# A change to a kernel

A Trainium2 kernel in Tile. Each change is traced through the code before it is run; then its result is given, and at the end why.

## The inputs

From the reference program:

~~~python
kernel_name = 'mk_conv_preact_d4_conv_nchw128_c5f77c'
~~~

The reference program's inputs, by name, type and shape:

~~~text
x: float32 [8, 128, 56, 56]
L0_conv_W_qkv: float32 [128, 384]
L0_conv_b_qkv: float32 [384]
L0_conv_lepe_w: float32 [128, 1, 3, 3]
L0_conv_lepe_b: float32 [128]
L0_conv_W_o: float32 [128, 128]
L0_conv_b_o: float32 [128]
L1_conv_gamma: float32 [128]
L1_conv_beta: float32 [128]
L1_conv_w_in: float32 [256, 128]
L1_conv_b_in: float32 [256]
L1_conv_w_ih: float32 [512, 256]
L1_conv_b_ih: float32 [512]
L1_conv_w_hh: float32 [512, 512]
L1_conv_b_hh: float32 [512]
L1_conv_w_out: float32 [128, 512]
L1_conv_b_out: float32 [128]
L2_conv_w3: float32 [128, 128, 3, 3]
L2_conv_w1: float32 [128, 128]
L2_conv_b: float32 [128, 128]
L3_conv_w1: float32 [128, 128, 3, 3]
L3_conv_w2: float32 [128, 128, 3, 3]
L3_conv_gamma1: float32 [128]
L3_conv_beta1: float32 [128]
L3_conv_mean1: float32 [128]
L3_conv_var1: float32 [128]
L3_conv_gamma2: float32 [128]
L3_conv_beta2: float32 [128]
L3_conv_mean2: float32 [128]
L3_conv_var2: float32 [128]
~~~

## The kernel

This version passes the check below. Parts that the changes do not touch are left out, as marked.

~~~python
import itertools
from contextlib import ExitStack
import numpy as np
import concourse.bass as bass
import concourse.tile as tile
from concourse import mybir
from concourse._compat import with_exitstack
F32 = mybir.dt.float32
I32 = mybir.dt.int32
U32 = mybir.dt.uint32
AF = mybir.ActivationFunctionType
ALU = mybir.AluOpType
AX = mybir.AxisListType
PSUM = bass.MemoryType.PSUM
P = 128
B = 8
HW = 56
NPX = HW * HW
NW = 7
WS = 8
NWIN = NW * NW
WPX = WS * WS
BLK = NW * WPX
NBLK = NPX // BLK
# ... lines 25 to 27 left out
KI, KH = RIN // P, RH // P
PW = HW + 2
EPS = 1e-5
NCH = 17
TC = 186
LEAD = NCH * TC - NPX
WARM = 56
CL = P // 4
VECTORS = (("gamma", 1), ("beta", 1), ("b_in", KI), ("b_ih", KH), ("b_hh", KH), ("b_out", 1))
SEAM = 4e-6
@with_exitstack
def conv_stack_kernel(ctx: ExitStack, tc: tile.TileContext, a: dict, out: bass.AP):
    nc = tc.nc
    const = ctx.enter_context(tc.tile_pool(name="const", bufs=1))
    xpool = ctx.enter_context(tc.tile_pool(name="x", bufs=1))
    small = ctx.enter_context(tc.tile_pool(name="small", bufs=2))
    dram = ctx.enter_context(tc.tile_pool(name="dram", bufs=1, space=bass.MemoryType.DRAM))
    X = xpool.tile([P, B, NPX], F32, name="X")
    xkeep = dram.tile([B, P, NPX], F32, name="xkeep")
    def load_const(name, shape, pool=None):
# ... lines 48 to 50 left out
    def load_x(b, lo, hi, engine):
        cols = slice(lo * BLK, hi * BLK)
        engine.dma_start(X[:, b, cols], a["x"][b][:, cols])
    for lo, hi in ((0, 2), (2, 4), (4, 6), (6, 7)):
# ... lines 55 to 58 left out
    root = const.tile([P, 1], F32, name="root")
# ... lines 60 to 62 left out
    def inv_std(var, n, name):
        sd = small.tile([P, n], F32, name=f"sd_{name}", tag=f"sd{n}")
        nc.scalar.activation(sd, var, AF.Sqrt, bias=eps)
# ... lines 66 to 68 left out
    def channel_stats(b, mv, name):
        st = small.tile([P, NBLK, 6], F32, name=f"st_{name}", tag="st")
        for i in range(NBLK):
            nc.vector.bn_stats(st[:, i, :], X[:, b, i * BLK : (i + 1) * BLK])
        nc.vector.bn_aggr(mv, st.rearrange("p i s -> p (i s)"))
    def group_stats(mean, var, n, psum, tag, name):
        pm = psum.tile([P, n], F32, name=f"pm_{name}", tag=tag)
        nc.tensor.matmul(pm, gavg, mean, start=True, stop=True)
        gm = small.tile([P, n], F32, name=f"gm_{name}", tag=f"gm{n}")
# ... lines 78 to 86 left out
    def group_norm(b, psum, tag, name, mv=None):
        if mv is None:
            mv = small.tile([P, 2], F32, name=f"mv_{name}", tag="mv")
            channel_stats(b, mv, name)
        gm, _, pv = group_stats(mv[:, 0:1], mv[:, 1:2], 1, psum, tag, name)
        _, r = inv_std(pv, 1, name)
        return gm, r
    keep = ctx.enter_context(tc.tile_pool(name="keep", bufs=1))
    broken = keep.tile([1, 1], I32, name="broken")
    held = keep.tile([P, KH * (NCH - 1) * B // 16], F32, name="held")
    between = ExitStack()
    samp = between.enter_context(tc.tile_pool(name="samp", bufs=2))
    with ExitStack() as l0:
# ... lines 100 to 119 left out
        for lo, hi in ((0, 4), (4, 7)):
# ... lines 121 to 140 left out
        qs, ks, selrs, v3s, lepes, os_, st1, norms = {}, {}, {}, {}, {}, {}, {}, {}
        later, tails = [], []
        def fill(pe, end=None, scalar=False):
# ... lines 144 to 154 left out
        def measure(b):
            st = norms[b] = {}
            mv = small.tile([P, 2], F32, name=f"mv0_{b}", tag="mv0", bufs=3)
            stt = small.tile([P, NBLK, 6], F32, name=f"st0_{b}", tag="st0", bufs=3)
            def stats(i):
                nc.vector.bn_stats(stt[:, i, :], X[:, b, i * BLK : (i + 1) * BLK])
                if i == NBLK - 1:
                    nc.vector.bn_aggr(mv, stt.rearrange("p i s -> p (i s)"))
            def mean_mm():
                st["pm"] = psum([P, 1], f"pm0_{b}")
                nc.tensor.matmul(st["pm"], gavg, mv[:, 0:1], start=True, stop=True)
            def mean_end():
                st["gm"] = small.tile([P, 1], F32, name=f"gm0_{b}", tag="gm0", bufs=4)
                nc.vector.tensor_copy(st["gm"], st["pm"])
                d = small.tile([P, 1], F32, name=f"d0_{b}", tag="d0")
                nc.vector.tensor_sub(d, mv[:, 0:1], st["gm"])
                st["e"] = small.tile([P, 1], F32, name=f"e0_{b}", tag="e0")
                nc.vector.tensor_mul(st["e"], d, d)
                nc.vector.tensor_add(st["e"], st["e"], mv[:, 1:2])
            def var_mm():
                st["pv"] = psum([P, 1], f"pv0_{b}")
                nc.tensor.matmul(st["pv"], gavg, st["e"], start=True, stop=True)
            def first_root():
                sd = small.tile([P, 1], F32, name="sd0", tag="sd1")
# ... lines 179 to 181 left out
                st["off"] = small.tile([P, 1], F32, name="off", tag="off", bufs=1)
                nc.vector.tensor_scalar(st["off"], st["gm"], st["r"], -1.0, ALU.mult, ALU.mult)
# ... lines 184 to 197 left out
        def preparation(b):
            st = norms.pop(b)
            xm = samp.tile([P, NWIN], F32, name=f"xm_{b}", tag="xm", bufs=1)
            first = samp.tile([P, NWIN, WPX], F32, name="vp_first", tag="kT") if b == 0 else None
# ... lines 202 to 209 left out
                    nc.vector.tensor_scalar(dst, src, st["gm"], st["r"], ALU.subtract, ALU.mult)
            def sums(i):
                wins = slice(i * NW, (i + 1) * NW)
                nc.vector.tensor_reduce(xm[:, wins], xw[:, wins, :], AX.X, ALU.add)
            def normal(i):
                normalise(i)
                sums(i)
# ... lines 217 to 266 left out
                    nc.tensor.matmul(st["pw"][:, s], wqkv[:, s * P : (s + 1) * P], xm, start=True, stop=True)
# ... lines 268 to 271 left out
                    nc.vector.tensor_scalar(t, st["pw"][:, s], mul, bias, ALU.mult, ALU.add)
# ... lines 273 to 297 left out
        def queries(b, i):
# ... lines 299 to 302 left out
            def end():
# ... lines 304 to 309 left out
        def neighbours(b, i):
            t = strip.tile([3 * CL, 4, (WS + 2) * PW], F32, name=f"v3_{b}_{i}", tag="v3", bufs=1)
            flat = vimg[b % 2].rearrange("(g c) u v -> c g (u v)", c=CL)
# ... lines 313 to 318 left out
        def depthwise(b, i):
            st = {}
            def mm():
                rows = v3s.pop((b, i)).rearrange("p g (u v) -> p g u v", v=PW)
# ... lines 323 to 329 left out
            def end():
# ... lines 331 to 340 left out
        def project(b, i):
            st, cols = {}, slice(i * BLK, (i + 1) * BLK)
            def mm():
                st["py"] = ps_p.tile([P, BLK], F32, name=f"py_{b}_{i}", tag="pp")
# ... lines 345 to 347 left out
            def end():
                nc.vector.scalar_tensor_tensor(X[:, b, cols], st["py"], bo, X[:, b, cols], ALU.add, ALU.add)
                later.append(lambda: nc.gpsimd.dma_start(xkeep[b][:, cols], X[:, b, cols]))
                tails.append(stats)
            def stats():
                if i == 0:
                    st1[b] = small.tile([P, NBLK, 6], F32, name=f"st1_{b}", tag="st1")
                nc.vector.bn_stats(st1[b][:, i, :], X[:, b, cols])
                if i == NW - 1:
                    nc.vector.bn_aggr(mv1[:, b, :], st1[b].rearrange("p i s -> p (i s)"))
# ... lines 358 to 474 left out
        END, FIRST = B * NWIN // 2, -2
        LIGHT, ONE, LONG = range(3)
        MANY = 11
# ... lines 478 to 482 left out
        def job(ready, due, get, scalar=False, size=ONE, name=None, behind=()):
# ... lines 484 to 488 left out
        ET = mybir.EngineType
        order = l0.enter_context(ExitStack())
        order.enter_context(tc.manual_schedule(engines={ET.PE, ET.Activation, ET.DVE, ET.Pool}))
# ... lines 492 to 499 left out
        stats, mean, var = made[measure, 0] = measure(0)
# ... lines 501 to 507 left out
        _, keys, image, pixels, means, route, normalise, sums = made[preparation, 0] = preparation(0)
# ... lines 509 to 527 left out
        def second():
# ... lines 529 to 544 left out
        for b in range(1, B):
            at = [FIRST + 1] * NBLK if b == 1 else [pair_of(b - 2, 0) + i for i in range(NBLK)]
# ... lines 547 to 554 left out
            at = [pair_of(b - 1, i * NW) - 6 for i in range(NBLK)]
            if b == 1:
                at = [max(t, 2 + 2 * i) for i, t in enumerate(at)]
# ... lines 558 to 569 left out
        for p in range(FIRST, END + 6):
# ... lines 571 to 573 left out
            one = next((t for t in ready if not t[4]), None)
            if long:
                one, two = one if len(ready) > MANY else None, long
            else:
                two = next((t for t in ready if t is not one), None)
# ... lines 579 to 630 left out
        for p in range(FIRST, END + 6):
            now, then = 0 <= p < END, 0 <= p + 1 < END
            one, two, light = (t and t[3]() for t in plan[p])
# ... lines 634 to 664 left out
        for _ in range(n):
            nc.tensor.matmul(t, gavg, gavg, start=True, stop=True)
    with ExitStack() as l1:
        c1 = l1.enter_context(tc.tile_pool(name="c1", bufs=1))
        pre = ExitStack()
        ps_1 = pre.enter_context(tc.tile_pool(name="ps_1", bufs=1, space=PSUM))
        whh, wih, win_t, wout = weights
        at = np.cumsum([0] + [n for _, n in VECTORS])
        gamma, beta, bin_, bih, bhh, bout = (vecs[:, lo:hi] for lo, hi in zip(at, at[1:]))
        borders = pre.enter_context(ExitStack())
        borders.enter_context(tc.manual_schedule(engines={mybir.EngineType.PE}))
# ... lines 676 to 684 left out
        gm, d, pv = group_stats(mean, var, B, ps_1, "pa", "l1")
        warm(14, ps_1, "pa")
        sd, r = inv_std(pv, B, "l1")
# ... lines 688 to 700 left out
        vb = c1.tile([P, 1], F32, name="vb1")
# ... lines 702 to 710 left out
        row = fast.enter_context(tc.tile_pool(name="row", bufs=2))
        ps_r = fast.enter_context(tc.tile_pool(name="ps_r", bufs=2, space=PSUM))
        ps_a = fast.enter_context(tc.tile_pool(name="ps_a", bufs=2, space=PSUM))
        def pieces(t):
            c = 0 if t >= LEAD else 1
            at = c * TC + t - LEAD
# ... lines 717 to 720 left out
        tiles = [rest[:, :, lo:hi] for lo, hi in zip(cuts, cuts[1:])]
        tiles.insert(-1, own_[:, : cuts[-2] - LEAD])
        tiles.append(own_[:, cuts[-2] - LEAD :])
        def stats(j):
            nc.vector.bn_stats(st2[:, j, :], tiles[j])
# ... lines 726 to 731 left out
        def prepare(s):
            xn = row.tile([P, 2, NCH, B], F32, name=f"xn_{s}", tag="xn")
            engine = nc.gpsimd if s else nc.vector
            for t in range(2):
                c, src = pieces(pixel(s) + t)
                if c:
                    nc.gpsimd.memset(xn[:, t, :c], 0.0)
                nc.gpsimd.tensor_tensor(
                    xn[:, t, c:], src,
                    ctr.rearrange("p (o b) -> p o b", o=1).broadcast_to((P, NCH - c, B)), ALU.subtract,
                )
                engine.tensor_tensor(
                    xn[:, t, c:], xn[:, t, c:],
                    scl.rearrange("p (o b) -> p o b", o=1).broadcast_to((P, NCH - c, B)), ALU.mult,
                )
            inp = row.tile([P, KI, 2, NCH, B], F32, name=f"inp_{s}", tag="inp")
            for m in range(KI):
                pi = ps_a.tile([P, 2, NCH, B], F32, name=f"pi_{s}_{m}", tag="pi")
                nc.tensor.matmul(pi, win_t[:, m * P : (m + 1) * P], xn, start=True, stop=True)
                th = row.tile([P, 2, NCH, B], F32, name=f"th_{s}_{m}", tag="th")
                nc.scalar.activation(th, pi, AF.Tanh, bias=bine[:, m : m + 1])
                nc.vector.scalar_tensor_tensor(
                    inp[:, m], pi, bine[:, m : m + 1], th, ALU.add, ALU.subtract,
                )
            return inp
# ... lines 757 to 760 left out
        def step(s, x, prev, hs, between=None):
            ps = [ps_r.tile([P, 2, NCH, B], F32, name=f"ps_{s}_{f}", tag=f"ps{f}") for f in range(2)]
            fresh = known(s) is None
# ... lines 764 to 777 left out
            if s < WARM:
                g = row.tile([P, KH, NCH, B], F32, name=f"gk_{s}", tag="gk", bufs=4)
                for m in range(KH):
                    nc.vector.tensor_scalar(g[:, m], ps[m // 2][:, m % 2], bg[:, m : m + 1], None, ALU.add)
# ... lines 782 to 785 left out
            for f in range(2):
                if prev:
                    mm(f, (2, 3), True)
                if fresh:
                    for i in range(2):
                        m = 2 * f + i
                        nc.scalar.activation(hs[f][:, s % 2, i], ps[f][:, i], AF.Tanh, bias=bg[:, m : m + 1])
                else:
                    v = row.tile([P, 2, NCH, B], F32, name=f"v_{s}_{f}", tag=f"v{f}")
                    nc.vector.tensor_tensor(v, ps[f], x[:, 2 * f : 2 * f + 2], ALU.add)
                    nc.scalar.activation(hs[f][:, s % 2], v, AF.Tanh)
        def outputs(s, hs):
            po = ps_a.tile([P, 2, NCH, B], F32, name=f"po_{s}", tag="po")
            def part(ks):
                for k in ks:
                    nc.tensor.matmul(po, wout[:, k, :], hs[k // 2][:, :, k % 2], start=(k == 0), stop=(k == KH - 1))
            def end():
                part((2, 3))
                for t in range(2):
                    c, dst = pieces(pixel(s) + t)
                    nc.vector.scalar_tensor_tensor(dst, po[:, t, c:], bout, dst, ALU.add, ALU.add)
            return [lambda: part((0, 1)), end]
        with tc.manual_schedule(engines={mybir.EngineType.PE}):
            END = WARM + TC
            x, prev, todo = prepare(0), None, []
            done = cuts[1:-1]
            for s in range(0, END, 2):
                hs = [row.tile([P, 2, 2, NCH, B], F32, name=f"hs{f}_{s}", tag=f"hs{f}", bufs=3) for f in range(2)]
                for t in range(2):
                    if known(s) is not None:
                        x = recall(s + t)
                    if todo:
                        todo.pop(0)()
                    step(s + t, x, hs if t else prev, hs)
                    if t == 0 and s + 2 < END and known(s + 2) is None:
                        nxt = prepare(s + 2)
# ... lines 822 to 824 left out
                if done and s >= WARM and pixel(s) > done[0] + 1:
                    stats(len(cuts) - 2 - len(done))
                    if len(done) == 1:
                        stats(len(cuts) - 2)
                    done.pop(0)
                x, prev = nxt, hs
                if s >= WARM:
                    todo = outputs(s, hs)
                if s + 2 == WARM:
                    first = [row.tile([P, 2, 2, NCH, B], F32, name=f"first{f}", tag=f"hs{f}", bufs=3) for f in range(2)]
                    for f in range(2):
                        nc.vector.tensor_copy(first[f][:, 1, :, 1:, :], hs[f][:, 1, :, : NCH - 1, :])
                        nc.gpsimd.memset(first[f][:, 1, :, 0, :], 0.0)
                        nc.gpsimd.tensor_copy(seam[:, 2 * f : 2 * f + 2], hs[f][:, 1, :, : NCH - 1, :])
                    prev = first
# ... lines 840 to 842 left out
            for j in range(len(tiles) - 2, len(tiles)):
                stats(j)
# ... lines 845 to 851 left out
        while part.shape[1] > held.shape[1]:
            half = part.shape[1] // 2
            out_ = part[:, :half] if half > held.shape[1] else held
            nc.gpsimd.tensor_tensor(out_, part[:, :half], part[:, half:], ALU.mult)
            part = out_
        nc.scalar.activation(root, prev[1][:, 1, 1, 0, 0:1], AF.Sqrt, bias=eps, scale=0.0)
        fast.close()
    between.close()
    def convolutions(held=None):
        with ExitStack() as l2:
            c2 = l2.enter_context(tc.tile_pool(name="c2", bufs=1))
            few = l2.enter_context(tc.tile_pool(name="few", bufs=2))
            ps_g = l2.enter_context(tc.tile_pool(name="ps_g", bufs=2, space=PSUM))
            def padded(pool, name, shape):
                p = pool.tile(shape, F32, name=name, tag=name)
                if len(shape) == 3:
                    nc.gpsimd.memset(p[:, 0:PW:PW - 1, :], 0.0)
                    nc.gpsimd.memset(p[:, :, 0:PW:PW - 1], 0.0)
                else:
                    nc.gpsimd.memset(p[:, :, 0:PW:PW - 1, :], 0.0)
                return p
            pad3 = padded(c2, "pad3", [P, PW, PW])
            p2 = ExitStack()
            pool2 = p2.enter_context(tc.tile_pool(name="pool2", bufs=1))
            ps_c = p2.enter_context(tc.tile_pool(name="ps_c", bufs=4, space=PSUM))
            pads = [pad3, padded(pool2, "pad2", [P, PW, PW])]
            g3 = pool2.tile([3 * CL, 4, PW * PW], F32, name="g3")
# ... lines 879 to 883 left out
            nc.sync.dma_start(m1, a["m1"])
            bmat = pool2.tile([P, P], F32, name="bmat")
            nc.sync.dma_start(bmat, a["L2_conv_b"])
            bsum = few.tile([P, 1], F32, name="bsum")
            bnv = few.tile([P, 2, 4], F32, name="bnv")
            for k in range(2):
                for v, n in enumerate(("gamma", "beta", "mean", "var")):
                    nc.sync.dma_start(
                        bnv[:, k, v : v + 1], a[f"L3_conv_{n}{k + 1}"].rearrange("(p o) -> p o", o=1)
                    )
            bns = few.tile([P, 2, 2], F32, name="bns")
            bn = [(bns[:, k, 0:1], bns[:, k, 1:2]) for k in range(2)]
            rows3 = g3.rearrange("p r (u v) -> p r u v", v=PW)
            CH = (0, 10, 18, 34, 50, PW)
            class Norm:
                def __init__(self, b, name, st=None):
                    self.b, self.name = b, name
                    self.mv = few.tile([P, 2], F32, name=f"mv_{name}", tag="mv2", bufs=3)
                    self.st = few.tile([P, NBLK, 6], F32, name=f"st_{name}", tag="st2") if st is None else st
                    self.known = st is not None
                def stats(self, i):
                    if not self.known:
                        nc.vector.bn_stats(self.st[:, i, :], X[:, self.b, i * BLK : (i + 1) * BLK])
                    if i == NBLK - 1:
                        nc.vector.bn_aggr(self.mv, self.st.rearrange("p i s -> p (i s)"))
                def mean_mm(self):
                    self.pm = ps_g.tile([P, 1], F32, name=f"pm_{self.name}", tag="pg")
                    nc.tensor.matmul(self.pm, gavg, self.mv[:, 0:1], start=True, stop=True)
                def mean_end(self):
                    self.gm = few.tile([P, 1], F32, name=f"gm_{self.name}", tag="gm2")
                    nc.vector.tensor_copy(self.gm, self.pm)
                    self.e = few.tile([P, 1], F32, name=f"e_{self.name}", tag="e2")
                    nc.vector.tensor_sub(self.e, self.mv[:, 0:1], self.gm)
                    nc.vector.tensor_mul(self.e, self.e, self.e)
                    nc.vector.tensor_add(self.e, self.e, self.mv[:, 1:2])
                def var_mm(self):
                    self.pv = ps_g.tile([P, 1], F32, name=f"pv_{self.name}", tag="pg")
                    nc.tensor.matmul(self.pv, gavg, self.e, start=True, stop=True)
# ... lines 922 to 931 stand in the diff
                        X[:, self.b, (lo - 1) * HW : (hi - 1) * HW].rearrange("p (u v) -> p u v", v=HW),
                        self.gm, self.r, ALU.subtract, ALU.mult,
                    )
            def spread(b, c):
                flat = pads[b % 2].rearrange("p u v -> p (u v)")
                lo, hi = CH[c] * PW, CH[c + 1] * PW
                for r in range(4):
                    for k in range(3):
                        n = hi - lo - k
                        dst = g3[k * CL : (k + 1) * CL, r, lo : lo + n]
                        src = flat[r * CL : (r + 1) * CL, lo + k : lo + k + n]
                        if r == k:
                            nc.scalar.copy(dst, src)
                        else:
                            (nc.sync, nc.gpsimd)[(r + k) % 2].dma_start(dst, src)
            pcs = {}
            def within(n):
                i = n % NBLK
                pcs[n] = ps_c.tile([P, WS, HW], F32, name=f"pc2_{n}", tag="pc")
                for dy in range(3):
                    for r in range(4):
                        nc.tensor.matmul(
                            pcs[n][r * CL : (r + 1) * CL], w3[:, dy, r, :],
                            rows3[:, r, i * WS + dy : i * WS + dy + WS, :HW], start=(dy == 0), stop=False,
                        )
            def between(n):
                b, i = divmod(n, NBLK)
                nc.tensor.matmul(
                    pcs[n], w1, pads[b % 2][:, 1 + i * WS : 1 + (i + 1) * WS, 1 : 1 + HW], start=False, stop=True
                )
            def add(n):
                b, i = divmod(n, NBLK)
                cols = slice(i * BLK, (i + 1) * BLK)
                nc.vector.scalar_tensor_tensor(
                    X[:, b, cols], pcs.pop(n).rearrange("p u v -> p (u v)"), bsum, X[:, b, cols], ALU.add, ALU.add
                )
# ... lines 968 to 983 stand in the diff
                    ga, be, me, va = (bnv[:, k, v : v + 1] for v in range(4))
                    sd = few.tile([P, 1], F32, name=f"sdb{k}", tag="sdb")
                    nc.scalar.activation(sd, va, AF.Sqrt, bias=eps)
                    nc.vector.reciprocal(sc, sd)
                    nc.vector.tensor_mul(sc, sc, ga)
                    nc.vector.tensor_mul(sh, me, sc)
                    nc.vector.tensor_sub(sh, be, sh)
            def judge():
                ones = few.tile([P, 1], F32, name="ones")
                worst = few.tile([P, 1], F32, name="worst")
                def gather():
                    nc.vector.memset(ones, 1.0)
                    nc.vector.tensor_reduce(worst, held, AX.X, ALU.min)
                def count():
                    pn = ps_g.tile([1, 1], F32, name="pn", tag="pg")
                    nc.tensor.matmul(pn, worst, ones, start=True, stop=True)
                    nc.vector.tensor_scalar(broken, pn, P - 0.5, None, ALU.is_lt)
                return gather, count
            ET = mybir.EngineType
            weights, verdict = [], None
            norms = [Norm(0, "l2_0", known if held is not None else None), Norm(1, "l2_1")]
            with ExitStack() as order:
                if held is not None:
                    order.enter_context(tc.manual_schedule(engines={ET.PE, ET.Activation, ET.DVE, ET.Pool}))
                for i in range(NBLK):
                    norms[0].stats(i)
                warm(8, ps_g, "pg")
                norms[0].mean_mm()
                norms[0].mean_end()
                norms[0].var_mm()
                warm(26, ps_g, "pg")
                norms[1].stats(0)
                norms[0].root()
                for c in range(5):
                    norms[0].normal([c])
                    spread(0, c)
                nc.vector.tensor_mul(w1, w1, m1)
                nc.vector.tensor_reduce(bsum, bmat, AX.X, ALU.add)
                for i in range(1, NBLK):
                    norms[1].stats(i)
                for n in range(B * NBLK):
                    b, i = divmod(n, NBLK)
                    if i == 0 and b + 2 <= B:
                        norms.append(Norm((b + 2) % B, f"l2_{b + 2}"))
                    then = norms[b + 1]
                    within(n)
                    if i == 1:
                        then.mean_mm()
                        then.mean_end()
                    if i == 2:
                        then.var_mm()
                        then.root()
                    if n % 2:
                        between(n - 1)
                        between(n)
                        add(n - 1)
                        add(n)
                    if i == 3:
                        then.normal([0, 1])
                        then.normal([2])
                        then.normal([3, 4])
                    if b + 1 < B:
                        for c in {3: (0, 1), 4: (2,), 6: (3, 4)}.get(i, ()):
                            spread(b + 1, c)
                    if b + 2 <= B:
                        norms[b + 2].stats(i)
                    if held is not None and b == 1 and i in (3, 5):
                        verdict = verdict or judge()
                        verdict[i == 5]()
                    if (b, i) == (1, 4):
                        batch_norms()
                    if i == 0 and b in (1, 3):
                        weights.append(transformed(f"w{(b + 1) // 2}c_t"))
                    if 1 <= b <= 4 and i >= 3:
                        for f in weights[-1][1][i - 3 + 4 * ((b - 1) % 2) :][:1]:
                            f()
            (ua, _), (ub, _) = weights
# ... lines 1061 to 1145 stand in the diff
    with tc.If(flag > 0):
        for b in range(B):
            nc.sync.dma_start(X[:, b, :], xkeep[b])
        with ExitStack() as l1:
            c1 = l1.enter_context(tc.tile_pool(name="c1b", bufs=1))
            sequential_rnn(tc, a, X, c1, *rnn_weights(nc, c1, a), bine, bg, bout, ctr, scl)
        convolutions()
def rnn_weights(nc, pool, a):
    win_t = pool.tile([P, RIN], F32, name="win_t")
    nc.sync.dma_start(win_t, a["w_in_t"])
    wih = pool.tile([P, KI, RH], F32, name="wih")
    nc.sync.dma_start(wih, a["w_ih_t"].rearrange("(k p) h -> p k h", p=P))
    whh = pool.tile([P, KH, RH], F32, name="whh")
    nc.sync.dma_start(whh, a["w_hh_t"].rearrange("(k p) h -> p k h", p=P))
    wout = pool.tile([P, KH, P], F32, name="wout")
    nc.sync.dma_start(wout, a["w_out_t"].rearrange("(k p) o -> p k o", p=P))
    return win_t, wih, whh, wout
def sequential_rnn(tc, a, X, c1, win_t, wih, whh, wout, bine, bg, bout, ctr, scl):
    nc = tc.nc
    with ExitStack() as st:
        seq = st.enter_context(tc.tile_pool(name="seq", bufs=1))
        row = st.enter_context(tc.tile_pool(name="seqrow", bufs=2))
        ps_r = st.enter_context(tc.tile_pool(name="sps_r", bufs=1, space=PSUM))
        ps_h = st.enter_context(tc.tile_pool(name="sps_h", bufs=1, space=PSUM))
        ps_a = st.enter_context(tc.tile_pool(name="sps_a", bufs=2, space=PSUM))
        _sequential_rnn(tc, a, X, seq, row, ps_r, ps_h, ps_a, win_t, wih, whh, wout, bine, bg, bout, ctr, scl)
def _sequential_rnn(tc, a, X, c1, row, ps_r, ps_h, ps_a, win_t, wih, whh, wout, bine, bg, bout, ctr, scl):
    nc = tc.nc
    xg = [c1.tile([P, HW, KH, B], F32, name=f"xg{i}", tag=f"xg{i}") for i in range(2)]
    hs = [
        [c1.tile([P, HW, 2, 32], F32, name=f"hs{i}{f}", tag=f"hs{i}{f}") for f in range(2)]
        for i in range(2)
    ]
    for h in hs[0] + hs[1]:
        nc.gpsimd.memset(h, 0.0)
    hsum = c1.tile([P, B], F32, name="hsum")
    nc.sync.dma_start(hsum, a["hsum"])
    RB = HW * B
    uid = itertools.count()
    def gate_inputs(off, dst):
        u = next(uid)
        state = {}
        def norm():
            xn = row.tile([P, HW, B], F32, name=f"xn_{u}", tag="xn")
            view = xn.rearrange("p t b -> p b t")
            nc.gpsimd.tensor_tensor(
                view, X[:, :, bass.ds(off, HW)],
                ctr.rearrange("p (b o) -> p b o", o=1).broadcast_to((P, B, HW)), ALU.subtract,
            )
            nc.gpsimd.tensor_tensor(
                xn, xn, scl.rearrange("p (o b) -> p o b", o=1).broadcast_to((P, HW, B)), ALU.mult
            )
            state["xn"] = xn.rearrange("p t b -> p (t b)")
            state["inp"] = row.tile([P, KI, RB], F32, name=f"inp_{u}", tag="inp")
        def shrink(m):
            pi = ps_a.tile([P, RB], F32, name=f"pi_{u}_{m}", tag="pa")
            nc.tensor.matmul(pi, win_t[:, m * P : (m + 1) * P], state["xn"], start=True, stop=True)
            th = row.tile([P, RB], F32, name=f"th_{u}_{m}", tag="th")
            nc.scalar.activation(th, pi, AF.Tanh, bias=bine[:, m : m + 1])
            nc.vector.scalar_tensor_tensor(
                state["inp"][:, m, :], pi, bine[:, m : m + 1], th, ALU.add, ALU.subtract
            )
        def gate_mm(m, k):
            if k == 0:
                state[m] = ps_a.tile([P, HW, B], F32, name=f"pg_{u}_{m}", tag="pa")
# ... lines 1211 to 1215 left out
            if k == KI - 1:
                nc.scalar.activation(dst[:, :, m, :], state[m], AF.Identity, bias=bg[:, m : m + 1])
        steps = [norm] + [lambda m=m: shrink(m) for m in range(KI)]
        steps += [lambda m=m, k=k: gate_mm(m, k) for m in range(KH) for k in range(KI)]
        return steps
    def outputs(off, h):
        u = next(uid)
        state = {}
        def mm(k):
            if k == 0:
                state["po"] = ps_a.tile([P, HW, B], F32, name=f"po_{u}", tag="pa")
            nc.tensor.matmul(state["po"], wout[:, k, :], h[k // 2][:, :, k % 2, :B], start=(k == 0), stop=(k == KH - 1))
            if k == KH - 1:
                xr = X[:, :, bass.ds(off, HW)]
                nc.vector.scalar_tensor_tensor(
                    xr, state["po"].rearrange("p t b -> p b t"), bout, xr, ALU.add, ALU.add
                )
        return [lambda k=k: mm(k) for k in range(KH)]
    def recur(i, between):
        u = next(uid)
        todo = list(between)
        every = HW / max(1, len(todo))
        for t in range(HW):
            src, at = (hs[i], t - 1) if t else (hs[1 - i], HW - 1)
            pa = [ps_r.tile([P, RH // 2], F32, name=f"pa_{u}_{t}_{f}", tag=f"pa{f}") for f in range(2)]
            for f in range(2):
                for k in range(KH):
                    nc.tensor.matmul(
                        pa[f][32 * k : 32 * k + 32, :], src[k // 2][:, at, k % 2, :],
# ... lines 1245 to 1255 left out
            while todo and (len(between) - len(todo)) * every <= t:
                todo.pop(0)()
        for step in todo:
            step()
    def row_pair(off, last):
        recur(0, gate_inputs(off + HW, xg[1]))
        recur(1, outputs(off, hs[0]) + ([] if last else gate_inputs(off + 2 * HW, xg[0])))
        for step in outputs(off + HW, hs[1]):
# ... lines 1264 to 1266 left out
    npair = HW // 2
    with tc.For_i(0, npair - 1, 1) as i:
        row_pair(i * (2 * HW), False)
    row_pair((npair - 1) * 2 * HW, True)
ORDER = np.arange(P).reshape(CL, 4).T.reshape(P)
def _layouts(inputs):
    g = {k: np.asarray(v) for k, v in inputs.items()}
    ch = np.arange(P)
    one = np.float32
    same = ORDER[:, None] % 4 == ORDER[None, :] % 4
    conv = lambda w: w[ORDER][:, ORDER].transpose(1, 2, 3, 0).reshape(P, 9, P)
    w3 = conv(g["L2_conv_w3"]).reshape(4, CL, 3, 3, 4, CL)
    lepe = np.zeros((3, CL, 3, 4, CL), one)
# ... lines 1280 to 1282 left out
    a = {
# ... lines 1284 to 1293 left out
        "ident": np.eye(P, dtype=one),
        "gavg": (ORDER[:, None] // 4 == ORDER[None, :] // 4).astype(one) / one(4),
        "hmask": (ch[:, None] // 16 % 2 == np.arange(2)[None, :]).astype(one),
        "own": (ch[:, None] // 64 == ch[None, :] // 16 % 2).astype(one),
        "hsum": (ch[:, None] % 32 == np.arange(B)[None, :]).astype(one),
        "m1": (~same).astype(one),
# ... lines 1300 to 1314 left out
def kernel(**inputs):
# ... lines 1316 to 1319 left out
    for name, v in _layouts(inputs).items():
        arrays[f"in_{name}_dram"] = v
        aps[name] = nc.dram_tensor(f"in_{name}_dram", v.shape, mybir.dt.from_np(v.dtype), kind="ExternalInput").ap()
# ... lines 1323 to 1328 left out
~~~

## The check

Each version is built for the chip and then run in the instruction-level simulator with its race detector on. The run must end, and the outputs must be finite and agree with the reference within bounds. A version can fail by a data race, a semaphore race, a deadlock, NaN or inf, wrong values, a read of memory that it has not written, or a refusal by the build. The simulator fills memory that was never written with NaN and refuses most reads of bytes that still belong to an earlier tile. Tile gives a tile its slot at its first write; tiles of one tag take their slots in the order in which the code first writes them, while other ready work may be reordered; a deadlock over slots is found when the kernel is built.

## Change 1, to the kernel above

~~~diff
--- before.py
+++ after.py
@@ -922,10 +922,12 @@
                 def root(self):
                     self.sd = few.tile([P, 1], F32, name=f"sd_{self.name}", tag="sd2")
                     nc.scalar.activation(self.sd, self.pv, AF.Sqrt, bias=eps)
+                def invert(self):
+                    self.r = few.tile([P, 1], F32, name=f"r_{self.name}", tag="r2")
+                    nc.vector.reciprocal(self.r, self.sd)
                 def normal(self, cs):
                     if cs[0] == 0:
-                        self.r = few.tile([P, 1], F32, name=f"r_{self.name}", tag="r2")
-                        nc.vector.reciprocal(self.r, self.sd)
+                        self.invert()
                     lo, hi = max(CH[cs[0]], 1), min(CH[cs[-1] + 1], PW - 1)
                     nc.vector.tensor_scalar(
                         pads[self.b % 2][:, lo:hi, 1 : 1 + HW],
@@ -968,16 +970,23 @@
             def transformed(name):
                 w = pool2.tile([P, 9, P], F32, name=f"t_{name}", tag="t")
                 nc.sync.dma_start(w, a[name])
-                u = c2.tile([P, 3, 4, P], F32, name=f"u_{name}", tag=f"u_{name}")
-                g = w.rearrange("p (y x) o -> p y x o", x=3)
-                one, two = u[:, :, 1, :], u[:, :, 2, :]
+                u = c2.tile([P, 3, 6, P], F32, name=f"u_{name}", tag=f"u_{name}")
+                g = w.rearrange("p (y x) o -> p x y o", x=3)
+                at = u.rearrange("p y k o -> p k y o")
+                dve = nc.vector
+                def first():
+                    dve.tensor_scalar(at[:, 0], g[:, 0], 0.25, None, ALU.mult)
+                    dve.tensor_copy(at[:, 5], g[:, 2])
                 return u, [
-                    lambda: nc.vector.tensor_copy(u[:, :, 0, :], g[:, :, 0, :]),
-                    lambda: nc.vector.tensor_copy(u[:, :, 3, :], g[:, :, 2, :]),
-                    lambda: nc.vector.tensor_add(two, g[:, :, 0, :], g[:, :, 2, :]),
-                    lambda: nc.vector.tensor_add(one, two, g[:, :, 1, :]),
-                    lambda: nc.vector.tensor_sub(two, two, g[:, :, 1, :]),
-                    lambda: nc.vector.tensor_scalar(u[:, :, 1:3, :], u[:, :, 1:3, :], 0.5, None, ALU.mult),
+                    first,
+                    lambda: dve.tensor_add(at[:, 2], g[:, 0], g[:, 2]),
+                    lambda: dve.tensor_add(at[:, 1], at[:, 2], g[:, 1]),
+                    lambda: dve.tensor_sub(at[:, 2], at[:, 2], g[:, 1]),
+                    lambda: dve.scalar_tensor_tensor(at[:, 4], g[:, 2], 4.0, g[:, 0], ALU.mult, ALU.add),
+                    lambda: dve.scalar_tensor_tensor(at[:, 3], g[:, 1], 2.0, at[:, 4], ALU.mult, ALU.add),
+                    lambda: dve.scalar_tensor_tensor(at[:, 4], g[:, 1], -2.0, at[:, 4], ALU.mult, ALU.add),
+                    lambda: (dve.tensor_scalar(at[:, 1:3], at[:, 1:3], -1.0 / 6, None, ALU.mult),
+                             dve.tensor_scalar(at[:, 3:5], at[:, 3:5], 1.0 / 24, None, ALU.mult)),
                 ]
             def batch_norms():
                 for k, (sc, sh) in enumerate(bn):
@@ -1061,85 +1070,152 @@
             p2.close()
             c3 = l2.enter_context(tc.tile_pool(name="c3", bufs=1))
             blk = l2.enter_context(tc.tile_pool(name="blk", bufs=2))
-            ps_w = l2.enter_context(tc.tile_pool(name="ps_w", bufs=3, space=PSUM))
-            H2 = HW // 2
-            va = padded(c3, "va", [P, 4, PW, H2])
-            vb = padded(c3, "vb", [P, 4, PW, H2])
+            ps_w = l2.enter_context(tc.tile_pool(name="ps_w", bufs=2, space=PSUM))
+            RB, H4 = 14, HW // 4
+            NB = HW // RB
+            CUT = (1, 2 + RB, 2 + 2 * RB, 2 + 3 * RB, PW - 1)
+            va = padded(c3, "va", [P, 6, PW, H4])
+            vb = padded(c3, "vb", [P, 6, PW, H4])
             edges = []
             for i in range(2):
-                e = c3.tile([P, WS, PW], F32, name=f"edge{i}", tag=f"edge{i}")
+                e = c3.tile([P, RB, PW], F32, name=f"edge{i}", tag=f"edge{i}")
                 nc.gpsimd.memset(e[:, :, 0:PW:PW - 1], 0.0)
                 edges.append(e)
-            def column_sums(v, rows, img):
-                d = [img[:, :, k : k + 2 * H2 - 1 : 2] for k in range(4)]
-                nc.gpsimd.tensor_tensor(v[:, 0, rows, :], d[0], d[2], ALU.subtract)
-                nc.vector.tensor_tensor(v[:, 1, rows, :], d[1], d[2], ALU.add)
-                nc.vector.tensor_tensor(v[:, 2, rows, :], d[2], d[1], ALU.subtract)
-                nc.gpsimd.tensor_tensor(v[:, 3, rows, :], d[1], d[3], ALU.subtract)
-            def conv3(u, v, i, name):
-                pc = ps_w.tile([P, 4, 256], F32, name=name, tag="pw")
-                m = [pc[:, k, : WS * H2].rearrange("p (y x) -> p y x", x=H2) for k in range(4)]
-                for k in (1, 2, 0, 3):
+            def column_sums(v, lo, img, name, quick=False):
+                n = img.shape[1]
+                rows = slice(lo, lo + n)
+                low, high = (img[:, :, k : k + HW].rearrange("p r (t k) -> p k r t", k=4) for k in (0, 2))
+                ab, ce, fg = (
+                    blk.tile([P, 2, RB + 1, H4], F32, name=f"{k}_{name}", tag=k, bufs=1 + (k == "ce"))[:, :, :n]
+                    for k in ("ab", "ce", "fg")
+                )
+                other = nc.vector if quick else nc.gpsimd
+                def differences():
+                    for k in range(2):
+                        nc.vector.scalar_tensor_tensor(
+                            ab[:, k], low[:, 1 + k], -4.0, high[:, 1 + k], ALU.mult, ALU.add
+                        )
+                    other.tensor_tensor(ce, high[:, 1:3], low[:, 1:3], ALU.subtract)
+                    nc.gpsimd.tensor_tensor(fg, low[:, 0:4:3], high[:, 0:4:3], ALU.subtract)
+                    other.tensor_tensor(v[:, 1, rows], ab[:, 1], ab[:, 0], ALU.add)
+                    other.tensor_tensor(v[:, 2, rows], ab[:, 1], ab[:, 0], ALU.subtract)
+                def ends():
+                    for k, m in ((3, 2.0), (4, -2.0)):
+                        nc.vector.scalar_tensor_tensor(v[:, k, rows], ce[:, 0], m, ce[:, 1], ALU.mult, ALU.add)
+                    nc.vector.scalar_tensor_tensor(v[:, 0, rows], fg[:, 0], 4.0, ce[:, 1], ALU.mult, ALU.add)
+                    nc.vector.scalar_tensor_tensor(v[:, 5, rows], ce[:, 0], -4.0, fg[:, 1], ALU.mult, ALU.subtract)
+                return differences, ends
+            def products(u, v, i, name):
+                pc = ps_w.tile([P, 3, 2, 256], F32, name=name, tag="pw")
+                for k, (bank, half) in ((1, (0, 0)), (3, (0, 1)), (2, (1, 0)), (4, (1, 1)), (0, (2, 0)), (5, (2, 1))):
                     for dy in range(3):
                         nc.tensor.matmul(
-                            m[k], u[:, dy, k, :], v[:, k, i * WS + dy : i * WS + dy + WS, :],
-                            start=(dy == 0), stop=(dy == 2),
+                            pc[:, bank, half, : RB * H4].rearrange("p (y x) -> p y x", x=H4), u[:, dy, k, :],
+                            v[:, k, i * RB + dy : i * RB + dy + RB, :], start=(dy == 0), stop=(dy == 2),
                         )
-                c = blk.tile([P, WS, H2], F32, name=f"c_{name}", tag="c")
-                nc.scalar.copy(c, m[1])
-                t = blk.tile([P, 2, WS, H2], F32, name=f"t_{name}", tag="t")
-                nc.vector.tensor_tensor(t[:, 0], c, m[2], ALU.add)
-                nc.vector.tensor_tensor(t[:, 1], c, m[2], ALU.subtract)
-                y = blk.tile([P, WS, H2, 2], F32, name=f"y_{name}", tag="yy")
-                nc.vector.tensor_tensor(y[:, :, :, 0], t[:, 0], m[0], ALU.add)
-                nc.vector.tensor_tensor(y[:, :, :, 1], t[:, 1], m[3], ALU.subtract)
+                return pc
+            def outputs(pc, name):
+                shape = [P, 2, RB * H4]
+                m = [pc[:, k, :, : RB * H4] for k in range(3)]
+                c, c2_, s, d, w = (
+                    blk.tile(shape, F32, name=f"{k}_{name}", tag=k, bufs=2 - (k == "cc"))
+                    for k in ("c", "cc", "s", "d", "w")
+                )
+                nc.scalar.copy(c, m[0])
+                nc.scalar.copy(c2_, m[1])
+                nc.vector.tensor_tensor(s, c, m[1], ALU.add)
+                nc.gpsimd.tensor_tensor(d, c, c2_, ALU.subtract)
+                nc.gpsimd.tensor_tensor(w[:, 0], s[:, 0], s[:, 1], ALU.add)
+                y = blk.tile([P, RB, H4, 4], F32, name=f"y_{name}", tag="y", bufs=3)
+                at = y.rearrange("p y x o -> p o (y x)")
+                nc.vector.scalar_tensor_tensor(at[:, 2], s[:, 1], 4.0, s[:, 0], ALU.mult, ALU.add)
+                nc.vector.scalar_tensor_tensor(at[:, 1], d[:, 1], 2.0, d[:, 0], ALU.mult, ALU.add)
+                nc.vector.scalar_tensor_tensor(w[:, 1], d[:, 1], 8.0, d[:, 0], ALU.mult, ALU.add)
+                nc.vector.tensor_tensor(at[:, 0:4:3], w, m[2], ALU.add)
                 return y.rearrange("p y x o -> p y (x o)")
-            def shift(b, gm, r):
-                sh = small.tile([P, 1], F32, name=f"sh_{b}", tag="sh")
-                nc.vector.tensor_mul(sh, gm, r)
-                nc.vector.tensor_sub(sh, bn[1][1], sh)
-                return dict(r=r, sh=sh)
-            def prepare(b):
-                end = {}
-                mv = small.tile([P, 2], F32, name=f"mv3_{b}", tag="mv")
-                def norm():
-                    gm, r = group_norm(b, ps_g, "pg", f"l3_{b}", mv)
-                    nc.vector.tensor_scalar(
-                        pad3[:, 1 : 1 + HW, 1 : 1 + HW], X[:, b, :].rearrange("p (u v) -> p u v", v=HW),
-                        gm, r, ALU.subtract, ALU.mult,
-                    )
-                    end.update(shift(b, gm, r))
-                half = HW // 2
-                sums = lambda y: column_sums(va, slice(1 + y, 1 + y + half), pad3[:, 1 + y : 1 + y + half, :])
-                stats = lambda: channel_stats(b, mv, f"l3_{b}")
-                return end, [stats, norm, lambda: sums(0), lambda: sums(half)]
-            def layer3(b, end):
-                then, steps = prepare(b + 1) if b + 1 < B else (None, [])
-                for i in range(NBLK):
-                    y = conv3(ua, va, i, f"pc3a_{b}_{i}")
-                    mid = edges[(b * NBLK + i) % len(edges)]
+            def shift(norm):
+                off = few.tile([P, 1], F32, name=f"off_{norm.name}", tag="off")
+                nc.vector.tensor_scalar(off, norm.gm, norm.r, -1.0, ALU.mult, ALU.mult)
+                sh = few.tile([P, 1], F32, name=f"sh_{norm.name}", tag="sh")
+                nc.vector.tensor_add(sh, bn[1][1], off)
+                norm.off, norm.sh = off, sh
+            def normal(norm, k):
+                lo, hi = CUT[k], CUT[k + 1]
+                nc.scalar.activation(
+                    pad3[:, lo:hi, 1 : 1 + HW],
+                    X[:, norm.b, (lo - 1) * HW : (hi - 1) * HW].rearrange("p (u v) -> p u v", v=HW),
+                    AF.Identity, bias=norm.off, scale=norm.r,
+                )
+            waiting = []
+            def settle():
+                for f in waiting:
+                    f()
+                waiting.clear()
+            def into_va(name, k, quick=False):
+                return column_sums(va, CUT[k], pad3[:, CUT[k] : CUT[k + 1], :], f"{name}_{k}", quick)
+            def layer3(b, norm, begin):
+                then = Norm(b + 1, f"l3_{b + 1}") if b + 1 < B else None
+                for i in range(NB):
+                    name = f"pc3a_{b}_{i}"
+                    pc = products(ua, va, i, name)
+                    if then and i == 2:
+                        then.mean_mm()
+                    if then and i == 3:
+                        then.var_mm()
+                    for f in begin.get(i, ()):
+                        f()
+                    y = outputs(pc, name)
+                    mid = edges[i % 2]
                     nc.scalar.activation(mid[:, :, 1 : 1 + HW], y, AF.Relu, bias=bn[0][1], scale=bn[0][0])
-                    column_sums(vb, slice(1 + i * WS, 1 + (i + 1) * WS), mid)
-                    if i == NBLK - 2 and steps:
-                        steps.pop(0)()
-                for i in range(NBLK):
-                    cols = slice(i * BLK, (i + 1) * BLK)
-                    y = conv3(ub, vb, i, f"pc3b_{b}_{i}")
-                    u = blk.tile([P, WS, HW], F32, name=f"u_{b}_{i}", tag="u")
-                    nc.scalar.activation(u, y, AF.Identity, bias=end["sh"], scale=bn[1][0])
-                    u = u.rearrange("p u v -> p (u v)")
-                    nc.vector.scalar_tensor_tensor(u, X[:, b, cols], end["r"], u, ALU.mult, ALU.add)
-                    y = blk.tile([P, BLK], F32, name=f"y_{b}_{i}", tag="y")
-                    nc.vector.scalar_tensor_tensor(y, u, 0.0, X[:, b, cols], ALU.max, ALU.add)
-                    nc.sync.dma_start(out[b][:, cols], y)
-                    if steps:
-                        steps.pop(0)()
+                    settle()
+                    first, second = column_sums(vb, 1 + i * RB, mid, name)
+                    if then and i == 0:
+                        for k in range(4):
+                            then.stats(k)
+                    first()
+                    waiting.append(second)
+                    if then and i == 1:
+                        for k in range(4, NBLK):
+                            then.stats(k)
+                    if then and i == 2:
+                        then.mean_end()
+                    if then and i == 3:
+                        then.root()
+                        then.invert()
+                        shift(then)
+                        normal(then, 0)
+                        normal(then, 1)
+                for i in range(NB):
+                    name = f"pc3b_{b}_{i}"
+                    pc = products(ub, vb, i, name)
+                    y = outputs(pc, name)
+                    nc.scalar.activation(y, y, AF.Identity, bias=norm.sh, scale=bn[1][0])
+                    settle()
+                    if then:
+                        first, second = into_va(f"va_{b}", i)
+                        first()
+                        waiting.append(second)
+                        if i < 2:
+                            normal(then, i + 2)
+                    flat, cols = y.rearrange("p u v -> p (u v)"), slice(i * RB * HW, (i + 1) * RB * HW)
+                    def residual(flat=flat, cols=cols):
+                        nc.vector.scalar_tensor_tensor(flat, X[:, b, cols], norm.r, flat, ALU.mult, ALU.add)
+                        nc.vector.scalar_tensor_tensor(flat, flat, 0.0, X[:, b, cols], ALU.max, ALU.add)
+                        nc.sync.dma_start(out[b][:, cols], flat)
+                    waiting.insert(0, residual)
                 return then
-            for lo, hi in ((1, 11), (11, 27), (27, 43), (43, 57)):
-                column_sums(va, slice(lo, hi), pad3[:, lo:hi, :])
-            end = shift(0, norms[B].gm, norms[B].r)
-            for b in range(B):
-                end = layer3(b, end)
+            with ExitStack() as order:
+                if held is not None:
+                    order.enter_context(tc.manual_schedule(engines={ET.PE, ET.Activation, ET.DVE, ET.Pool}))
+                norm = norms[B]
+                for k in range(2):
+                    for f in into_va("begin", k, True):
+                        f()
+                shift(norm)
+                begin = {k - 2: [lambda k=k: [f() for f in into_va("begin", k)]] for k in (2, 3)}
+                for b in range(B):
+                    norm = layer3(b, norm, {} if b else begin)
+                settle()
     convolutions(held)
     flag = nc.values_load(broken[0:1, 0:1], min_val=0, max_val=1,
                           skip_runtime_bounds_check_because="the result of a comparison")
~~~

### Trace

1. The hunks in order.
   - `Norm`: `invert` is split out of `normal`; it allocates tag `r2` in `few` and runs the reciprocal.
   - `transformed`: `u` goes from [P,3,4,P] to [P,3,6,P]; the list of steps goes from 6 to 8.
   - The third hunk replaces the layer-3 code. `ps_w` has bufs=2 with 3-bank tiles. `va`/`vb` are [P,6,58,14] and the edges [P,14,58]. New tags in `blk` are `ab`, `ce`, `fg`, `c`, `cc`, `s`, `d`, `w`, `y`. `column_sums` is split into `differences` and `ends`, a `waiting` list defers work, and everything is under `manual_schedule` when `held` is given.

2. `invert`. Does every caller write `self.r` before it is read? `normal([0,1])` in layer 2 still calls it, because `cs[0] == 0`. In layer 3 `then.invert()` comes after `then.root()` and before `shift(then)`. `norms[B]` gets its `r` from `then.normal([0, 1])` at b=7, i=3. Closed by those lines.

3. Eight weight steps. The dispatcher is `weights[-1][1][i - 3 + 4 * ((b - 1) % 2) :][:1]`. For b=1, i=3..6 gives indices 0..3; for b=2 it gives 4..7; b=3 and b=4 serve the second set. All eight run. The second `w` (tag `t`, bufs=1) is requested at b=3, i=0, after index 7 at b=2, i=6, so its slot is free.

4. Weight values. `at[1]` = -(g0+g1+g2)/6, `at[2]` = -(g0-g1+g2)/6, `at[3]` = (g0+2g1+4g2)/24, `at[4]` = (g0-2g1+4g2)/24, and the ends are g0/4 and g2. This is the 4-output, 3-tap transform.

5. Input values. `low[k]` is d[k] and `high[k]` is d[k+2]. `ab` = (d3-4d1, d4-4d2), so planes 1 and 2 are -4d1-4d2+d3+d4 and 4d1-4d2-d3+d4. `ce` = (d3-d1, d4-d2) gives planes 3 and 4. `fg` = (d0-d2, d3-d5) gives plane 0 = 4d0-5d2+d4 and plane 5 = 4d1-5d3+d5. All match the transform.

6. Output values. Bank 0 holds (m1,m3), bank 1 (m2,m4), bank 2 (m0,m5). `s` and `d` are the sum and difference of banks 0 and 1. Outputs 0 and 3 take `w + m[2]`, output 1 is d0+2d1, output 2 is s0+4s1, and `w[:, 1]` is d0+8d1. Correct.

7. PSUM. A `pw` tile is 3·2·256·4 = 6144 B, three banks; two make six, and `ps_g` takes two: eight in all. Two groups share a bank, but the first has issued its `stop=True` before the second's `start` matmul. The Trainium skill's PSUM page says `first_mm` clears bits and not data, so the finished half keeps its values. GpSimd operands: `ab`, `ce`, `fg`, `c`, `c2_`, `s`, `d`, `w`, `v` and the image views of `pad3` and the edges are all SBUF, so none is illegal.

8. SBUF. X is 100352 B, `pad3` 13456, the two `u` 18432, `va`+`vb` 38976, the edges 6496. `blk` takes 4·1680 + 9·1568 + 3·3136 = 30240 before slots are padded to 32 B. Together that is 207952 of about 212992 B (208 KiB). The rest is `const`, `small`, `keep` and `few`, partly declared in lines left out; visible tiles are mostly 32 to 200 B each. The margin of about 4,900 B is tight and the sum cannot be completed.

9. Slots of `ab`, `ce`, `fg`. `bufs=1 + (k == "ce")` gives ab=1, ce=2, fg=1. `ab` is written and read only inside `differences`. `fg` is written in `differences` by `nc.gpsimd.tensor_tensor(fg, ...)` and last read in `ends` by the two DVE operations for planes 0 and 5. Is another `differences` ever issued between a `differences` and its own deferred `ends`?

10. The ordinary trips. In each `layer3` loop, `settle()` runs just before the next `column_sums`/`into_va` first half. So the deferred `ends` is issued before the next `fg` write, and one slot suffices there. The same holds across the boundary from the second loop to the next image's first loop.

11. The begin trips, b=0. `begin` is `{0: k=2, 1: k=3}`, and each entry runs both halves of `into_va("begin", k)` at once. At i=0, `waiting` is empty and `fg_begin_2` is written and read. Then `outputs`, `settle()`, and `first()` of `pc3a_0_0` write `fg_pc3a_0_0`; `waiting.append(second)` leaves its `ends` unissued.

12. At i=1 the order of lines is `products`, then `for f in begin.get(i, ())`, then `outputs`, the Relu, and only then `settle()`. So the begin entry for k=3 issues `differences` (a GpSimd write of `fg_begin_3`) and `ends` on DVE, while `ends` of `pc3a_0_0` still sits in `waiting`. With one `fg` slot, the write of `fg_begin_3` needs the release of `fg_pc3a_0_0`.

13. That release needs DVE's `ends` for `pc3a_0_0`, issued by the later `settle()`. Could DVE run it earlier? `order.enter_context(tc.manual_schedule(engines={ET.PE, ET.Activation, ET.DVE, ET.Pool}))` is active, since the first call is `convolutions(held)`, and it keeps DVE in written order. DVE must first do `ends` of `begin_3`, whose plane-0 operation reads `fg_begin_3`. That waits for GpSimd, GpSimd waits for the slot, and the slot waits for a later DVE instruction. The cycle is closed. `ce` has two slots and does not join it.

14. Weighing. The arithmetic, banks and weight steps hold. The SBUF total is tight but not shown to exceed the limit. The `fg` cycle at b=0, i=1 follows from the printed lines on every schedule that keeps the fixed engine orders, and a slot cycle is found when the kernel is built. The forecast is a deadlock over the single `fg` slot.

Verdict before the run: it deadlocks (chance of passing: 5 in 100).

### Result

The version deadlocked.

~~~text
DeadlockException: Deadlock detected!
Tile fg_begin_3_43138 (needed by I-43142, InstTensorTensor from kernel.py::1099) is waiting for a slot of tag 'fg' of pool 'blk' (bufs=1); all of that tag's slots are held by fg_pc3a_0_0_43106.
If the tiles on a line above must be live at the same time, raise bufs= for their tag or give some of them another tag.
  line 1400, in kernel: with tile.TileContext(nc) as tc:
~~~

## Trying a fix

Steps 11 to 13 found this. `fg_begin_3_43138`, needed by I-43142, waits for the one slot (bufs=1) held by `fg_pc3a_0_0_43106`, whose reads are still in `waiting`. Settling before each begin entry issues them first; a second slot would spend scarce SBUF.

~~~diff
--- before.py
+++ after.py
@@ -1164,4 +1164,5 @@
                         then.var_mm()
                     for f in begin.get(i, ()):
+                        settle()
                         f()
                     y = outputs(pc, name)
~~~

At i=1 DVE now receives the deferred `ends` of `pc3a_0_0` before anything of `begin_3`, so `fg` is free when GpSimd needs it. The later `settle()` finds an empty list, and at i=0 the added one does too. No byte is added, so the SBUF total of step 8 stays tight but unchanged. Other deferred tiles, `y` with three slots and `ce` with two, have room. The remaining risk is a fault in the large change that the deadlock hid. Chance of passing: 88 in 100.

The patched version passed the check.

The run confirms that one `fg` slot suffices once `settle()` precedes the begin entry, and that no fault lay hidden behind the deadlock for the check; the patched version was not run on a chip. The patch cures the fault for the check. It gives up the delay of one deferred `ends`, that of `pc3a_0_0`, past the `outputs` of i=1. Two slots for `fg` would break the cycle too, but at 1680 B or more they do not fit beside `const`, `small`, `keep` and `few`; that was not run.

## Why change 1 failed

The deciding rule, read from `bufs=1 + (k == "ce")` and the fixed engine orders, is that the last reads of one `fg` tile must not stand, in DVE's order, behind an instruction that waits for the write of the next one. Before the change no such wait existed: `column_sums` wrote straight into `v` without scratch tiles or a deferred half, and the sums for the first image were all issued before `layer3` began.

On a chip. The build stops while the instructions are being ordered, so no program exists and nothing reaches a chip.

The trace in hindsight. Steps 11 to 13 decided it and hold; step 9 had asked the right question. Two slips in step 1 had no effect. It lists `c` and `y` among the new tags of `blk`, but the removed lines already gave tiles of `blk` the tags `c` and `y`. It also puts everything under `manual_schedule`, but the memsets of `va`, `vb` and the edges are issued before that `with` begins. Step 8 rested partly on tiles in lines left out. The patched version keeps the same buffers, so its pass settles that the space suffices and that the arithmetic of steps 4 to 6 agrees with the reference within the bounds.

To carry over. When a change splits work into a first half issued now and a second half put on a list for later, check every other caller of the same function that runs before the list is emptied. With a single-slot tag and fixed engine orders, nothing that stands before the deferred reads in their engine's order may depend on the next write of that tag.
